# A change to a kernel

A Trainium2 kernel in Tile for eight cores. Each change is traced through the code before it is run; then its result is given, and at the end why.

## The inputs

From the reference program:

~~~python
kernel_name = 'mk_prb_d1_jaxref_r8_58ccf2'
~~~

The reference program's inputs, by name, type and shape, before any split over the cores:

~~~text
L0_attn_x: bfloat16 [2, 1024, 256]
L0_attn_W_q: bfloat16 [256, 256]
L0_attn_W_k: bfloat16 [256, 64]
L0_attn_W_v: bfloat16 [256, 64]
L0_attn_W_o: bfloat16 [256, 256]
L0_ffn_Wr: bfloat16 [256, 8]
L0_ffn_Wg: bfloat16 [8, 256, 256]
L0_ffn_Wu: bfloat16 [8, 256, 256]
L0_ffn_Wd: bfloat16 [8, 256, 256]
~~~

## The kernel

This version passes the check below.

~~~python
import math
import ml_dtypes
import numpy as np
import concourse.bass as bass
from concourse import mybir
BF = mybir.dt.bfloat16
F32 = mybir.dt.float32
ACT = mybir.ActivationFunctionType
ALU = mybir.AluOpType
AX = mybir.AxisListType
S = 1024
D = 256
NH = 16
NKV = 4
HD = 16
NE = 8
LIMIT = 7.0
EPS = 1e-5
def input_shard_spec():
    return {"L0_attn_x": ("core_a", None, None)}
def rope_tables():
    pos = np.arange(S, dtype=np.float64)
    half = HD // 2
    freq = 1.0 / 10000.0 ** (np.arange(half) / half)
    ang = pos[None, :] * freq[:, None]
    c = np.repeat(np.cos(ang), 2, axis=0)
    s = np.repeat(np.sin(ang), 2, axis=0)
    csk = np.tile(np.concatenate([c, s], 0), (4, 1))
    cos = np.tile(c, (8, 1))
    sin = np.tile(s, (8, 1))
    csk2 = np.concatenate([csk, csk], 1).astype(ml_dtypes.bfloat16)
    cs = np.stack([cos, sin], 1).astype(ml_dtypes.bfloat16)
    return csk2, cs
def kernel(tc, ins, outs):
    nc = tc.nc
    x_d = ins["L0_attn_x"]
    out_d = outs[0]
    csk_np, cs_np = rope_tables()
    csk_d = nc.inline_tensor(csk_np, name="rope_k")
    cs_d = nc.inline_tensor(cs_np, name="rope_q")
    id_d = nc.inline_tensor(np.eye(128).astype(ml_dtypes.bfloat16), name="ident128")
    from contextlib import ExitStack
    with ExitStack() as st:
        const = st.enter_context(tc.sbuf_pool(name="const", bufs=1))
        work = st.enter_context(tc.sbuf_pool(name="work", bufs=3))
        epool = st.enter_context(tc.sbuf_pool(name="epool", bufs=8))
        ps = st.enter_context(tc.psum_pool(name="ps", bufs=1))
        count = [0]
        def bank(b, shape, dt=F32):
            count[0] += 1
            return ps.tile(shape, dt, offset=2048 * b, name="ps%d" % count[0])
        x_sb = const.tile([128, 8, D], BF, name="x_sb")
        cs = const.tile([128, 2, 256], BF, name="cs")
        csk = const.tile([128, S], BF, name="csk")
        pid = nc.sync.partition_id()
        off = nc.sync.snap((pid % 4) * 256)
        def load_x(b, o):
            nc.sync.dma_start(out=x_sb[:, 2 * b:2 * b + 2, :], in_=x_d[0, bass.ds(o, 256), :].rearrange("(t p) d -> p t d", p=128))
        load_x(0, off)
        offs = [off] + [nc.sync.snap(((pid + b) % 4) * 256) for b in range(1, 4)]
        load_x(1, offs[1])
        nc.sync.dma_start(out=cs[:], in_=cs_d[:, :, bass.ds(off, 256)])
        nc.sync.dma_start(out=csk[:], in_=csk_d[:, bass.ds(off, S)])
        load_x(2, offs[2])
        load_x(3, offs[3])
        wq = const.tile([128, 2, D], BF, name="wq")
        wk = const.tile([128, 2, 64], BF, name="wk")
        wv = const.tile([128, 2, 64], BF, name="wv")
        wr = const.tile([128, 2, NE], BF, name="wr")
        wo = const.tile([128, 2, D], BF, name="wo")
        ident = const.tile([128, 128], BF, name="ident")
        kp = "(k p) n -> p k n"
        nc.scalar.dma_start(out=wq[:], in_=ins["L0_attn_W_q"].rearrange(kp, p=128))
        nc.scalar.dma_start(out=wk[:], in_=ins["L0_attn_W_k"].rearrange(kp, p=128))
        nc.scalar.dma_start(out=ident[:], in_=id_d[:, :])
        nc.scalar.dma_start(out=wv[:], in_=ins["L0_attn_W_v"].rearrange(kp, p=128))
        nc.scalar.dma_start(out=wr[:], in_=ins["L0_ffn_Wr"].rearrange(kp, p=128))
        wg = const.tile([128, NE, 2, D], BF, name="wg")
        wu = const.tile([128, NE, 2, D], BF, name="wu")
        wd = const.tile([128, NE, 2, D], BF, name="wd")
        ek = "e (k p) n -> p e k n"
        for e0 in range(0, NE, 2):
            for w, nm in ((wg, "L0_ffn_Wg"), (wu, "L0_ffn_Wu"), (wd, "L0_ffn_Wd")):
                nc.sync.dma_start(out=w[:, e0:e0 + 2], in_=ins[nm][e0:e0 + 2].rearrange(ek, p=128))
        nc.sync.dma_start(out=wo[:], in_=ins["L0_attn_W_o"].rearrange(kp, p=128))
        eps_t = const.tile([128, 1], F32, name="eps_t")
        ones = const.tile([128, 128], BF, name="ones")
        vaug = const.tile([128, 8, NKV, HD + 1], BF, name="vaug")
        wqa = const.tile([128, 2, NH, 2, HD], BF, name="wqa")
        wqb = const.tile([128, 2, NH, 2, HD], BF, name="wqb")
        wkx = const.tile([128, 2, NKV, 2, HD], BF, name="wkx")
        stats = const.tile([128, 8, 6], F32, name="stats")
        mv = const.tile([128, 8, 2], F32, name="mv")
        rstd = const.tile([128, 8], F32, name="rstd")
        nmr = const.tile([128, 8], F32, name="nmr")
        xn = const.tile([128, 8, D], BF, name="xn")
        xnT = const.tile([128, 2, S], BF, name="xnT")
        xT = const.tile([128, 2, 256], BF, name="xT")
        kk = const.tile([128, S], BF, name="kk")
        qq = const.tile([128, 4, 256], BF, name="qq")
        lg = const.tile([128, 2, NE], F32, name="lg")
        wgt = const.tile([128, 2, NE], BF, name="wgt")
        wbc = const.tile([128, NE, 256], BF, name="wbc")
        act_t = const.tile([128, 2, NE, 2, 128], BF, name="act_t")
        fin = const.tile([128, 2, D], BF, name="fin")
        attn = const.tile([128, 2, NH, HD], BF, name="attn")
        every = const.tile([128, 2, 8, D], BF, name="every")
        def prep_weights():
            nc.gpsimd.memset(eps_t[:], EPS)
            nc.gpsimd.memset(ones[:], 1.0)
            nc.gpsimd.memset(vaug[:, :, :, HD:HD + 1], 1.0)
            wqa_v = wqa[:].rearrange("p k h u d -> p (k h) u d")
            wq_h = wq[:].rearrange("p k (h d) -> p (k h) d", d=HD).unsqueeze(2).to_broadcast([128, 2 * NH, 2, HD])
            nc.scalar.copy(out=wqa_v, in_=wq_h)
            wqb_v = wqb[:].rearrange("p k h u (i two) -> p (k h) u i two", two=2)
            wq_p = wq[:].rearrange("p k (h i two) -> p (k h) i two", two=2, i=8)
            for u in range(2):
                nc.gpsimd.tensor_copy(out=wqb_v[:, :, u, :, 1], in_=wq_p[:, :, :, 0])
                nc.vector.tensor_scalar(out=wqb_v[:, :, u, :, 0], in0=wq_p[:, :, :, 1], scalar1=-1.0, scalar2=None, op0=ALU.mult)
            wkx_v = wkx[:].rearrange("p k h u d -> p (k h) u d")
            wkx_p = wkx[:].rearrange("p k h u (i two) -> p (k h) u i two", two=2)
            wk_h = wk[:].rearrange("p k (h d) -> p (k h) d", d=HD)
            wk_p = wk[:].rearrange("p k (h i two) -> p (k h) i two", two=2, i=8)
            nc.vector.tensor_copy(out=wkx_v[:, :, 0, :], in_=wk_h)
            nc.vector.tensor_scalar(out=wkx_p[:, :, 1, :, 0], in0=wk_p[:, :, :, 1], scalar1=-1.0, scalar2=None, op0=ALU.mult)
            nc.vector.tensor_copy(out=wkx_p[:, :, 1, :, 1], in_=wk_p[:, :, :, 0])
        def ln_stats(t):
            nc.vector.bn_stats(out=stats[:, t, :], in_=x_sb[:, t, :])
        def ln_aggr(t):
            nc.vector.bn_aggr(out=mv[:, t, :], in_=stats[:, t, :])
        def ln_sqrt(t0, t1):
            nc.scalar.activation(rstd[:, t0:t1], mv[:, t0:t1, 1], ACT.Sqrt, bias=eps_t[:], scale=1.0)
        def ln_rstd(t0, t1):
            nc.vector.reciprocal(rstd[:, t0:t1], rstd[:, t0:t1])
            nc.vector.scalar_tensor_tensor(nmr[:, t0:t1], mv[:, t0:t1, 0], -1.0, rstd[:, t0:t1], ALU.mult, ALU.mult)
        def ln_norm(eng, t):
            if eng is nc.scalar:
                eng.activation(xn[:, t, :], x_sb[:, t, :], ACT.Identity, bias=nmr[:, t:t + 1], scale=rstd[:, t:t + 1])
            else:
                eng.tensor_scalar(out=xn[:, t, :], in0=x_sb[:, t, :], scalar1=rstd[:, t:t + 1], scalar2=nmr[:, t:t + 1], op0=ALU.mult, op1=ALU.add)
        def transposes(b, dst, src, tiles, eng):
            n = len(tiles)
            pt = bank(b, [128, 2, n, 128], BF)
            for j, t in enumerate(tiles):
                for k in range(2):
                    nc.tensor.transpose(pt[:, k, j, :], src[:, t, k * 128:(k + 1) * 128], ident[:])
            view = pt[:].rearrange("p k t c -> p k (t c)")
            if eng is nc.scalar:
                eng.copy(out=dst, in_=view)
            else:
                eng.tensor_copy(out=dst, in_=view)
        def kproj(b, c0, n):
            pk = bank(b, [128, n])
            for k in range(2):
                nc.tensor.matmul(pk[:], wkx[:, k].rearrange("p h u d -> p (h u d)"), xnT[:, k, c0:c0 + n], start=(k == 0), stop=(k == 1))
            return lambda: nc.vector.tensor_tensor(kk[:, c0:c0 + n], pk[:], csk[:, c0:c0 + n], ALU.mult)
        def vproj(b, t0, n):
            pv = bank(b, [128, n, 64])
            for t in range(n):
                for k in range(2):
                    nc.tensor.matmul(pv[:, t, :], xnT[:, k, (t0 + t) * 128:(t0 + t + 1) * 128], wv[:, k, :], start=(k == 0), stop=(k == 1))
            return lambda: nc.scalar.copy(out=vaug[:, t0:t0 + n, :, 0:HD], in_=pv[:].rearrange("p t (g d) -> p t g d", d=HD))
        def qproj(b, h, second):
            pq = bank(b, [128, 4, 128])
            src = wqb if second else wqa
            for rep in range(4):
                for k in range(2):
                    lhsT = src[:, k, rep * 4:rep * 4 + 4].rearrange("p h u d -> p (h u d)")
                    nc.tensor.matmul(pq[:, rep, :], lhsT, xnT[:, k, h * 128:(h + 1) * 128], start=(k == 0), stop=(k == 1))
            q = work.tile([128, 4, 128], BF, tag="q%d" % second, bufs=2, name="q%d" % second)
            tab = cs[:, 1 if second else 0, h * 128:(h + 1) * 128].unsqueeze(1).to_broadcast([128, 4, 128])
            return q, lambda: nc.vector.tensor_tensor(q[:], pq[:], tab, ALU.mult)
        def qadd(h, qa, qb):
            nc.vector.tensor_tensor(qq[:, :, h * 128:(h + 1) * 128], qa[:], qb[:], ALU.add)
        def router_logits(b):
            prt = bank(b, [128, 3, NE])
            for t in range(2):
                for k in range(2):
                    nc.tensor.matmul(prt[:, t, :], xT[:, k, t * 128:(t + 1) * 128], wr[:, k, :], start=(k == 0), stop=(k == 1))
            for k in range(2):
                nc.tensor.matmul(prt[:, 2, :], ones[:], wr[:, k, :], start=(k == 0), stop=(k == 1))
            rt = const.tile([128, 3, NE], F32, name="rt")
            mx = const.tile([128, 2, 8], F32, name="mx")
            negm = const.tile([128, 2], F32, name="negm")
            nm1 = const.tile([128, 2], F32, name="nm1")
            nc.vector.tensor_copy(out=rt[:], in_=prt[:])
            nc.vector.tensor_scalar(out=negm[:], in0=mv[:, 0:2, 0], scalar1=-1.0, scalar2=None, op0=ALU.mult)
            for t in range(2):
                nc.vector.scalar_tensor_tensor(lg[:, t, :], rt[:, 2, :], negm[:, t:t + 1], rt[:, t, :], ALU.mult, ALU.add)
            nc.vector.tensor_tensor(lg[:], lg[:], rstd[:, 0:2].unsqueeze(2).to_broadcast([128, 2, NE]), ALU.mult)
            for t in range(2):
                nc.vector.max(out=mx[:, t, :], in_=lg[:, t, :])
            nc.vector.tensor_scalar(out=nm1[:], in0=mx[:, :, 0], scalar1=-1.0, scalar2=None, op0=ALU.mult)
            return mx, nm1
        def router_exp(nm1):
            ex = const.tile([128, 2, NE], F32, name="ex")
            for t in range(2):
                nc.scalar.activation(ex[:, t, :], lg[:, t, :], ACT.Exp, bias=nm1[:, t:t + 1], scale=1.0)
            return ex
        def router_weights(mx, ex):
            msk = const.tile([128, 2, NE], F32, name="msk")
            den2 = const.tile([128, 2], F32, name="den2")
            for t in range(2):
                nc.vector.scalar_tensor_tensor(msk[:, t, :], lg[:, t, :], mx[:, t, 1:2], ex[:, t, :], ALU.is_ge, ALU.mult)
            nc.vector.tensor_reduce(out=den2[:], in_=msk[:], axis=AX.X, op=ALU.add)
            nc.vector.reciprocal(den2[:], den2[:])
            nc.vector.tensor_tensor(wgt[:], msk[:], den2[:].unsqueeze(2).to_broadcast([128, 2, NE]), ALU.mult)
        def w_broadcast(b, e0):
            pw = bank(b, [128, 2, 256])
            for e in range(2):
                for t in range(2):
                    nc.tensor.matmul(pw[:, e, t * 128:(t + 1) * 128], wgt[:, t, e0 + e:e0 + e + 1].to_broadcast([128, 128]), ident[:], start=True, stop=True)
            nc.vector.tensor_scalar(out=wbc[:, e0:e0 + 2, :], in0=pw[:], scalar1=0.5, scalar2=None, op0=ALU.mult)
        def ffn_mm(p):
            h, e = divmod(p, NE)
            gu = bank(7, [128, 2, 2, 128])
            for m, w in enumerate((wg, wu)):
                for c in range(2):
                    for k in range(2):
                        nc.tensor.matmul(gu[:, m, c, :], w[:, e, k, c * 128:(c + 1) * 128], xnT[:, k, h * 128:(h + 1) * 128], start=(k == 0), stop=(k == 1))
            return gu
        def ffn_evac(p, gu):
            g = work.tile([128, 2, 2, 128], BF, tag="gu", name="gu_sb")
            nc.vector.tensor_copy(out=g[:], in_=gu[:])
            return g
        def ffn_tanh(g):
            t = work.tile([128, 2, 128], F32, tag="t", name="t")
            nc.scalar.activation(t[:], g[:, 0], ACT.Tanh, scale=0.5)
            return t
        def ffn_post(p, g, t, eng):
            h, e = divmod(p, NE)
            a = work.tile([128, 2, 128], BF, tag="a", name="a")
            nc.vector.scalar_tensor_tensor(a[:], t[:], 1.0, g[:, 0], ALU.add, ALU.mult)
            nc.vector.tensor_scalar(out=a[:], in0=a[:], scalar1=2 * LIMIT, scalar2=-2 * LIMIT, op0=ALU.min, op1=ALU.max)
            uw = work.tile([128, 2, 128], BF, tag="uw", name="uw")
            wb = wbc[:, e, h * 128:(h + 1) * 128].unsqueeze(1).to_broadcast([128, 2, 128])
            eng.tensor_tensor(uw[:], g[:, 1], wb, ALU.mult)
            eng.tensor_tensor(act_t[:, h, e], a[:], uw[:], ALU.mult)
        DS = D - HD
        def down(p, o):
            h, e = divmod(p, NE)
            for c in range(2):
                nc.tensor.matmul(o, act_t[:, h, e, c, :], wd[:, e, c, 0:DS], start=False, stop=True, skip_group_check=True)
        def scores(s):
            h, kt = divmod(s, 8)
            bufs = [bank(2 * ((2 * s + j) % 3), [128, 2, 512]) for j in range(2)]
            for g in range(4):
                p0 = 32 * g
                nc.tensor.matmul(bufs[g // 2][:, g % 2, :], kk[p0:p0 + 32, kt * 128:(kt + 1) * 128], qq[p0:p0 + 32, :, h * 128:(h + 1) * 128], start=True, stop=True)
            return bufs
        def expo(sc):
            e = epool.tile([128, 2, 4, 128], BF, tag="e", name="e")
            nc.scalar.activation(e[:].rearrange("p g r q -> p (g r q)"), sc[:].rearrange("p g q -> p (g q)"), ACT.Exp, scale=0.25)
            return e
        def av_step(step, e, av):
            kt, pair = divmod(step % 16, 2)
            for gi in range(2):
                g = 2 * pair + gi
                for rep in range(4):
                    hd = rep * 4 + g
                    nc.tensor.matmul(av[:, hd * (HD + 1):(hd + 1) * (HD + 1)], e[:, gi, rep, :], vaug[:, kt, g, :], start=(step % 16 == 0 and gi == 0 and rep == 0), stop=True, skip_group_check=True)
        NA = NH * (HD + 1)
        def attn_norm(h, av):
            view = av[:, 0:NA].rearrange("p (n d) -> p n d", d=HD + 1)
            rec = work.tile([128, NH], F32, tag="rec", name="rec")
            nc.vector.reciprocal(rec[:], view[:, :, HD])
            nc.vector.tensor_tensor(attn[:, h], view[:, :, 0:HD], rec[:].unsqueeze(2).to_broadcast([128, NH, HD]), ALU.mult)
        def attn_out(h, av, b1, b2):
            o = av[:, NA:512]
            def tail_columns():
                o2 = bank(b2, [128, HD])
                for e in range(NE):
                    for c in range(2):
                        nc.tensor.matmul(o2[:], act_t[:, h, e, c, :], wd[:, e, c, DS:D], start=(e == 0 and c == 0), stop=False)
                return o2
            o2 = tail_columns() if b1 != b2 else None
            pt = bank(b1, [128, 2, 128], BF)
            flat = attn[:, h].rearrange("p n d -> p (n d)")
            for k in range(2):
                nc.tensor.transpose(pt[:, k, :], flat[:, k * 128:(k + 1) * 128], ident[:])
            aT = work.tile([128, 2, 128], BF, tag="aT", name="aT")
            nc.vector.tensor_copy(out=aT[:], in_=pt[:])
            for k in range(2):
                nc.tensor.matmul(o, aT[:, k, :], wo[:, k, 0:DS], start=False, stop=True, skip_group_check=True)
            o2 = o2 or tail_columns()
            for k in range(2):
                nc.tensor.matmul(o2[:], aT[:, k, :], wo[:, k, DS:D], start=False, stop=(k == 1))
            nc.vector.tensor_tensor(fin[:, h, 0:DS], o, x_sb[:, h, 0:DS], ALU.add)
            nc.vector.tensor_tensor(fin[:, h, DS:D], o2[:], x_sb[:, h, DS:D], ALU.add)
        def exchange(h):
            with tc.collective(replica_groups=[list(range(8))], shared_outs=[every[:, h]], sems=1) as cc:
                (recv,) = cc.sems
                cc.remote_dma_broadcast_einops(every[:, h], fin[:, h], remote_sem=recv, repeat="R p f -> S p R f")
                cc.wait_inc(recv, 16, acquire=[every[:, h]])
            nc.sync.dma_start(out=out_d.rearrange("b (r t p) d -> t p (b r) d", p=128, t=2)[h], in_=every[:, h])
        E = mybir.EngineType
        with tc.manual_schedule(engines={E.PE, E.Activation, E.DVE, E.Pool}):
            prep_weights()
            ln_stats(0)
            ln_aggr(0)
            ln_sqrt(0, 1)
            ln_stats(1)
            ln_aggr(1)
            ln_rstd(0, 1)
            ln_norm(nc.vector, 0)
            transposes(4, xnT[:, :, 0:128], xn, [0], nc.scalar)
            ln_stats(2)
            ln_stats(3)
            k0 = kproj(5, 0, 128)
            qa, qam = qproj(6, 0, 0)
            qb, qbm = qproj(7, 0, 1)
            ln_aggr(2)
            ln_aggr(3)
            ln_sqrt(1, 4)
            k0()
            qam()
            ln_rstd(1, 4)
            for t in range(1, 4):
                ln_norm(nc.scalar, t)
            qbm()
            qadd(0, qa, qb)
            sc = scores(0)
            for t in range(4, 8):
                ln_stats(t)
            for t in range(4, 8):
                ln_aggr(t)
            ln_sqrt(4, 8)
            ln_rstd(4, 8)
            for t in range(4, 8):
                ln_norm(nc.gpsimd, t)
            transposes(4, xnT[:, :, 128:512], xn, [1, 2, 3], nc.vector)
            km = kproj(5, 128, 384)
            km()
            es = {}
            es[0] = expo(sc[0])
            vm = vproj(6, 0, 4)
            vm()
            qa, qam = qproj(7, 1, 0)
            qam()
            qb, qbm = qproj(6, 1, 1)
            qbm()
            qadd(1, qa, qb)
            es[1] = expo(sc[1])
            sc = scores(1)
            transposes(7, xT[:], x_sb, [0, 1], nc.vector)
            transposes(6, xnT[:, :, 512:1024], xn, [4, 5, 6, 7], nc.vector)
            mx, nm1 = router_logits(7)
            km = kproj(7, 512, 512)
            km()
            ex = router_exp(nm1)
            router_weights(mx, ex)
            vm = vproj(6, 4, 4)
            vm()
            gu = ffn_mm(0)
            g = ffn_evac(0, gu)
            t = ffn_tanh(g)
            pend = (0, g, t)
            w_broadcast(6, 0)
            w_broadcast(7, 2)
            w_broadcast(6, 4)
            w_broadcast(7, 6)
            sched = {w: w + 1 for w in range(0, 8)}
            sched.update({w: w for w in range(9, 16)})
            av = None
            done = 0
            for w in range(0, 16):
                if w > 0:
                    es[2 * w] = expo(sc[0])
                    if w == 8:
                        av_step(15, es[15], av)
                        attn_norm(0, av)
                    elif w != 9:
                        av_step(2 * w - 1, es[2 * w - 1], av)
                p = sched.get(w)
                gu = ffn_mm(p) if p is not None else None
                if pend is not None:
                    ffn_post(*pend, nc.gpsimd if pend[0] < 8 else nc.vector)
                if w > 0:
                    nsc = scores(w + 1) if w < 15 else None
                    es[2 * w + 1] = expo(sc[1])
                    sc = nsc
                if w == 0:
                    av = bank(6, [128, 512])
                    av_step(0, es[0], av)
                elif w == 8:
                    attn_out(0, av, 7, 7)
                    exchange(0)
                elif w == 9:
                    av = bank(6, [128, 512])
                    for s_ in (16, 17, 18):
                        av_step(s_, es[s_], av)
                else:
                    av_step(2 * w, es[2 * w], av)
                if pend is not None and w != 8:
                    down(pend[0], av[:, NA:512])
                held = pend if w == 8 else None
                if w == 9:
                    down(8, av[:, NA:512])
                if gu is not None:
                    g = ffn_evac(p, gu)
                    t = ffn_tanh(g)
                    pend = (p, g, t)
                else:
                    pend = None
            av_step(31, es[31], av)
            if pend is not None:
                ffn_post(*pend, nc.vector)
                down(pend[0], av[:, NA:512])
            attn_norm(1, av)
            attn_out(1, av, 0, 2)
            exchange(1)
~~~

## The check

Each version is built for the chip and then run in the instruction-level simulator with its race detector on. The run must end, and the outputs must be finite and agree with the reference within bounds. A version can fail by a data race, a semaphore race, a deadlock, NaN or inf, wrong values, a read of memory that it has not written, or a refusal by the build. The simulator fills memory that was never written with NaN and refuses most reads of bytes that still belong to an earlier tile. Tile gives a tile its slot at its first write; tiles of one tag take their slots in the order in which the code first writes them, while other ready work may be reordered; a deadlock over slots is found when the kernel is built. The race detector takes semaphore waits and drains, with what follows from them, as order. Queue order serves between TensorE's matmuls and transposes, except in the row-tile case below; on another engine it does not order a compute instruction's write after an earlier compute instruction's read, whatever the distance. It also counts as data races, when nothing orders them, two engines on one PSUM bank and 32-partition quadrant, reads included; two matmuls from different row tiles of one tiling mode into one bank and quadrant; and two Pool instructions in which different Q7 cores both read or both write the same 16 partitions, the cores being counted from each operand's start partition. A wait on an engine's compute instruction covers its earlier compute instructions. Most reads of SBUF or PSUM bytes last written under another tensor's name are refused, padding included.

## Change 1, to the kernel above

~~~diff
--- before.py
+++ after.py
@@ -42,8 +42,8 @@
     from contextlib import ExitStack
     with ExitStack() as st:
         const = st.enter_context(tc.sbuf_pool(name="const", bufs=1))
-        work = st.enter_context(tc.sbuf_pool(name="work", bufs=3))
-        epool = st.enter_context(tc.sbuf_pool(name="epool", bufs=8))
+        work = st.enter_context(tc.sbuf_pool(name="work", bufs=4))
+        epool = st.enter_context(tc.sbuf_pool(name="epool", bufs=14))
         ps = st.enter_context(tc.psum_pool(name="ps", bufs=1))
         count = [0]
         def bank(b, shape, dt=F32):
@@ -58,11 +58,10 @@
             nc.sync.dma_start(out=x_sb[:, 2 * b:2 * b + 2, :], in_=x_d[0, bass.ds(o, 256), :].rearrange("(t p) d -> p t d", p=128))
         load_x(0, off)
         offs = [off] + [nc.sync.snap(((pid + b) % 4) * 256) for b in range(1, 4)]
-        load_x(1, offs[1])
+        for b in range(1, 4):
+            load_x(b, offs[b])
         nc.sync.dma_start(out=cs[:], in_=cs_d[:, :, bass.ds(off, 256)])
         nc.sync.dma_start(out=csk[:], in_=csk_d[:, bass.ds(off, S)])
-        load_x(2, offs[2])
-        load_x(3, offs[3])
         wq = const.tile([128, 2, D], BF, name="wq")
         wk = const.tile([128, 2, 64], BF, name="wk")
         wv = const.tile([128, 2, 64], BF, name="wv")
@@ -84,7 +83,7 @@
                 nc.sync.dma_start(out=w[:, e0:e0 + 2], in_=ins[nm][e0:e0 + 2].rearrange(ek, p=128))
         nc.sync.dma_start(out=wo[:], in_=ins["L0_attn_W_o"].rearrange(kp, p=128))
         eps_t = const.tile([128, 1], F32, name="eps_t")
-        ones = const.tile([128, 128], BF, name="ones")
+        ones = const.tile([128, 512], BF, name="ones")
         vaug = const.tile([128, 8, NKV, HD + 1], BF, name="vaug")
         wqa = const.tile([128, 2, NH, 2, HD], BF, name="wqa")
         wqb = const.tile([128, 2, NH, 2, HD], BF, name="wqb")
@@ -108,6 +107,8 @@
         def prep_weights():
             nc.gpsimd.memset(eps_t[:], EPS)
             nc.gpsimd.memset(ones[:], 1.0)
+            junk = const.tile([128, 1], F32, name="junk")
+            nc.scalar.activation(junk[:], eps_t[:], ACT.Sqrt)
             nc.gpsimd.memset(vaug[:, :, :, HD:HD + 1], 1.0)
             wqa_v = wqa[:].rearrange("p k h u d -> p (k h) u d")
             wq_h = wq[:].rearrange("p k (h d) -> p (k h) d", d=HD).unsqueeze(2).to_broadcast([128, 2 * NH, 2, HD])
@@ -159,7 +160,7 @@
             for t in range(n):
                 for k in range(2):
                     nc.tensor.matmul(pv[:, t, :], xnT[:, k, (t0 + t) * 128:(t0 + t + 1) * 128], wv[:, k, :], start=(k == 0), stop=(k == 1))
-            return lambda: nc.scalar.copy(out=vaug[:, t0:t0 + n, :, 0:HD], in_=pv[:].rearrange("p t (g d) -> p t g d", d=HD))
+            return lambda: nc.vector.tensor_copy(out=vaug[:, t0:t0 + n, :, 0:HD], in_=pv[:].rearrange("p t (g d) -> p t g d", d=HD))
         def qproj(b, h, second):
             pq = bank(b, [128, 4, 128])
             src = wqb if second else wqa
@@ -178,7 +179,7 @@
                 for k in range(2):
                     nc.tensor.matmul(prt[:, t, :], xT[:, k, t * 128:(t + 1) * 128], wr[:, k, :], start=(k == 0), stop=(k == 1))
             for k in range(2):
-                nc.tensor.matmul(prt[:, 2, :], ones[:], wr[:, k, :], start=(k == 0), stop=(k == 1))
+                nc.tensor.matmul(prt[:, 2, :], ones[:, 0:128], wr[:, k, :], start=(k == 0), stop=(k == 1))
             rt = const.tile([128, 3, NE], F32, name="rt")
             mx = const.tile([128, 2, 8], F32, name="mx")
             negm = const.tile([128, 2], F32, name="negm")
@@ -205,15 +206,18 @@
             nc.vector.tensor_reduce(out=den2[:], in_=msk[:], axis=AX.X, op=ALU.add)
             nc.vector.reciprocal(den2[:], den2[:])
             nc.vector.tensor_tensor(wgt[:], msk[:], den2[:].unsqueeze(2).to_broadcast([128, 2, NE]), ALU.mult)
-        def w_broadcast(b, e0):
-            pw = bank(b, [128, 2, 256])
-            for e in range(2):
-                for t in range(2):
-                    nc.tensor.matmul(pw[:, e, t * 128:(t + 1) * 128], wgt[:, t, e0 + e:e0 + e + 1].to_broadcast([128, 128]), ident[:], start=True, stop=True)
-            nc.vector.tensor_scalar(out=wbc[:, e0:e0 + 2, :], in0=pw[:], scalar1=0.5, scalar2=None, op0=ALU.mult)
-        def ffn_mm(p):
+        w_dram = st.enter_context(tc.tile_pool(name="dram", bufs=1, space=bass.MemoryType.DRAM)).tile([NE, 256], BF, name="w_dram")
+        def w_broadcast(b):
+            pw = bank(b, [NE, 256])
+            for t in range(2):
+                nc.tensor.matmul(pw[:, t * 128:(t + 1) * 128], wgt[:, t, :], ident[:], start=True, stop=True)
+            wT = const.tile([NE, 256], BF, name="wT")
+            nc.vector.tensor_scalar(out=wT[:], in0=pw[:], scalar1=0.5, scalar2=None, op0=ALU.mult)
+            nc.sync.dma_start(out=w_dram[:, :], in_=wT[:])
+            nc.sync.dma_start(out=wbc[:], in_=w_dram[:, :].unsqueeze(0).to_broadcast([128, NE, 256]))
+        def ffn_mm(p, b=7):
             h, e = divmod(p, NE)
-            gu = bank(7, [128, 2, 2, 128])
+            gu = bank(b, [128, 2, 2, 128])
             for m, w in enumerate((wg, wu)):
                 for c in range(2):
                     for k in range(2):
@@ -296,116 +300,137 @@
         E = mybir.EngineType
         with tc.manual_schedule(engines={E.PE, E.Activation, E.DVE, E.Pool}):
             prep_weights()
+            warm = bank(0, [128, 512])
+            for _ in range(11):
+                nc.tensor.matmul(warm[:], ones[:, 0:128], ones[:], start=True, stop=True)
             ln_stats(0)
             ln_aggr(0)
             ln_sqrt(0, 1)
             ln_stats(1)
-            ln_aggr(1)
             ln_rstd(0, 1)
             ln_norm(nc.vector, 0)
             transposes(4, xnT[:, :, 0:128], xn, [0], nc.scalar)
+            ln_aggr(1)
             ln_stats(2)
+            ln_aggr(2)
             ln_stats(3)
+            ln_aggr(3)
+            ln_sqrt(1, 4)
+            ln_stats(4)
+            ln_rstd(1, 4)
+            for t in range(1, 4):
+                ln_norm(nc.scalar, t)
             k0 = kproj(5, 0, 128)
             qa, qam = qproj(6, 0, 0)
             qb, qbm = qproj(7, 0, 1)
-            ln_aggr(2)
-            ln_aggr(3)
-            ln_sqrt(1, 4)
+            ln_stats(5)
             k0()
-            qam()
-            ln_rstd(1, 4)
-            for t in range(1, 4):
-                ln_norm(nc.scalar, t)
-            qbm()
-            qadd(0, qa, qb)
-            sc = scores(0)
-            for t in range(4, 8):
-                ln_stats(t)
+            ln_stats(6)
+            ln_stats(7)
             for t in range(4, 8):
                 ln_aggr(t)
             ln_sqrt(4, 8)
+            transposes(4, xnT[:, :, 128:512], xn, [1, 2, 3], nc.scalar)
+            qam()
+            qbm()
+            qadd(0, qa, qb)
             ln_rstd(4, 8)
             for t in range(4, 8):
                 ln_norm(nc.gpsimd, t)
-            transposes(4, xnT[:, :, 128:512], xn, [1, 2, 3], nc.vector)
+            es = {}
+            sc = scores(0)
+            es[0] = expo(sc[0])
             km = kproj(5, 128, 384)
             km()
-            es = {}
-            es[0] = expo(sc[0])
             vm = vproj(6, 0, 4)
             vm()
-            qa, qam = qproj(7, 1, 0)
+            es[1] = expo(sc[1])
+            sc = scores(1)
+            transposes(7, xnT[:, :, 512:1024], xn, [4, 5, 6, 7], nc.vector)
+            km = kproj(6, 512, 512)
+            km()
+            es[2] = expo(sc[0])
+            gu = ffn_mm(0)
+            transposes(6, xT[:], x_sb, [0, 1], nc.vector)
+            g = ffn_evac(0, gu)
+            es[3] = expo(sc[1])
+            sc = scores(2)
+            mx, nm1 = router_logits(6)
+            t = ffn_tanh(g)
+            ex = router_exp(nm1)
+            p0 = (0, g, t)
+            vm = vproj(6, 4, 4)
+            vm()
+            gu = ffn_mm(1)
+            es[4] = expo(sc[0])
+            router_weights(mx, ex)
+            w_broadcast(6)
+            g = ffn_evac(1, gu)
+            qa, qam = qproj(6, 1, 0)
             qam()
+            es[5] = expo(sc[1])
+            sc = scores(3)
+            t = ffn_tanh(g)
+            p1 = (1, g, t)
             qb, qbm = qproj(6, 1, 1)
             qbm()
             qadd(1, qa, qb)
-            es[1] = expo(sc[1])
-            sc = scores(1)
-            transposes(7, xT[:], x_sb, [0, 1], nc.vector)
-            transposes(6, xnT[:, :, 512:1024], xn, [4, 5, 6, 7], nc.vector)
-            mx, nm1 = router_logits(7)
-            km = kproj(7, 512, 512)
-            km()
-            ex = router_exp(nm1)
-            router_weights(mx, ex)
-            vm = vproj(6, 4, 4)
-            vm()
-            gu = ffn_mm(0)
-            g = ffn_evac(0, gu)
-            t = ffn_tanh(g)
-            pend = (0, g, t)
-            w_broadcast(6, 0)
-            w_broadcast(7, 2)
-            w_broadcast(6, 4)
-            w_broadcast(7, 6)
-            sched = {w: w + 1 for w in range(0, 8)}
-            sched.update({w: w for w in range(9, 16)})
+            gu = ffn_mm(2)
+            evac = (2, gu)
             av = None
-            done = 0
-            for w in range(0, 16):
-                if w > 0:
-                    es[2 * w] = expo(sc[0])
-                    if w == 8:
-                        av_step(15, es[15], av)
-                        attn_norm(0, av)
-                    elif w != 9:
-                        av_step(2 * w - 1, es[2 * w - 1], av)
-                p = sched.get(w)
-                gu = ffn_mm(p) if p is not None else None
-                if pend is not None:
-                    ffn_post(*pend, nc.gpsimd if pend[0] < 8 else nc.vector)
-                if w > 0:
-                    nsc = scores(w + 1) if w < 15 else None
-                    es[2 * w + 1] = expo(sc[1])
-                    sc = nsc
-                if w == 0:
+            todo = list(range(6))
+            posts = [p0, p1]
+            downs = []
+            for w in range(3, 16):
+                es[2 * w] = expo(sc[0])
+                if w == 3:
                     av = bank(6, [128, 512])
-                    av_step(0, es[0], av)
-                elif w == 8:
+                elif w == 9:
+                    attn_norm(0, av)
+                eng = nc.vector if w in (10, 11, 12, 15) else nc.gpsimd
+                for item in posts:
+                    ffn_post(*item, eng)
+                    downs.append(item[0])
+                posts = []
+                if evac is not None:
+                    g = ffn_evac(*evac)
+                if w == 10:
+                    av = bank(6, [128, 512])
+                if w != 9:
+                    for s_ in todo[:3]:
+                        av_step(s_, es[s_], av)
+                    todo = todo[3:]
+                if w == 15:
+                    gu = ffn_mm(15, 0)
+                nsc = scores(w + 1) if w < 15 else None
+                es[2 * w + 1] = expo(sc[1])
+                sc = nsc
+                if evac is not None:
+                    posts.append((evac[0], g, ffn_tanh(g)))
+                todo += [2 * w, 2 * w + 1]
+                if w not in (8, 9):
+                    for s_ in todo[:2]:
+                        av_step(s_, es[s_], av)
+                    todo = todo[2:]
+                while downs and (downs[0] < 8) == (w < 10) and w != 9:
+                    down(downs.pop(0), av[:, NA:512])
+                if w == 9:
+                    while downs and downs[0] < 8:
+                        down(downs.pop(0), av[:, NA:512])
                     attn_out(0, av, 7, 7)
                     exchange(0)
-                elif w == 9:
-                    av = bank(6, [128, 512])
-                    for s_ in (16, 17, 18):
-                        av_step(s_, es[s_], av)
+                if w < 15:
+                    gu = ffn_mm(w)
+                    evac = (w, gu)
                 else:
-                    av_step(2 * w, es[2 * w], av)
-                if pend is not None and w != 8:
-                    down(pend[0], av[:, NA:512])
-                held = pend if w == 8 else None
-                if w == 9:
-                    down(8, av[:, NA:512])
-                if gu is not None:
-                    g = ffn_evac(p, gu)
-                    t = ffn_tanh(g)
-                    pend = (p, g, t)
-                else:
-                    pend = None
-            av_step(31, es[31], av)
-            if pend is not None:
-                ffn_post(*pend, nc.vector)
-                down(pend[0], av[:, NA:512])
+                    evac = (15, gu)
+            for s_ in todo:
+                av_step(s_, es[s_], av)
+            g = ffn_evac(*evac)
+            t = ffn_tanh(g)
             attn_norm(1, av)
-            attn_out(1, av, 0, 2)
+            for item in posts + [(15, g, t)]:
+                ffn_post(*item, nc.vector)
+                down(item[0], av[:, NA:512])
+            attn_out(1, av, 4, 2)
             exchange(1)
~~~

### Trace

1. Hunks in order.
 - Pools: `work` goes to 4 buffers and `epool` to 14.
 - Loads: x blocks 1 to 3 are issued before `cs` and `csk`.
 - `ones` becomes [128, 512]; `junk` and a Sqrt activation enter `prep_weights`.
 - `vproj` evacuates on VectorE; the router slices `ones[:, 0:128]`.
 - `w_broadcast(b)` now goes PSUM, `wT`, `w_dram`, `wbc`; `ffn_mm` takes a bank.
 - Schedule: 11 warm matmuls in bank 0, a reordered prologue, a loop from w=3 to 15 with lists `todo`, `posts`, `downs` and `evac`, and `attn_out(1, av, 4, 2)`.

2. Loads and space. The same `offs[b]` values feed the same slices of `x_sb`, and `cs`/`csk` keep their offsets. Growth per partition is 6 × 2 KiB for `e`, 768 B for `ones`, a few KiB in `work`, and the small new tiles `junk` and `wT`. The three weight tiles take 24 KiB and `every` 8 KiB, so the total is far below 208 KiB.

3. `junk`. `nc.scalar.activation(junk[:], eps_t[:], ACT.Sqrt)` reads `eps_t`, which the Pool memset two lines above writes under that name. The input is positive, and nothing reads `junk`. No NaN comes from it.

4. Warm matmuls. Both operands are `ones`, fully set by memset. The output is [128, 512] F32, exactly one bank. Does `scores(0)` in bank 0 race with them, since it uses 32-row tiles? Its operands come from `k0()` and `qadd(0, qa, qb)` on VectorE, and those wait for `kproj`/`qproj` matmuls issued after the warm ones. A wait on a PE instruction covers the earlier ones, so the order exists.

5. `vproj` on VectorE reads F32 PSUM and writes bf16 SBUF columns 0:HD. Column HD comes from the Pool memset. VectorE may read PSUM, and the one input is legal.

6. `w_broadcast(6)`. `wgt[:, t, :]` is lhsT [128, 8] and `ident` is rhs [128, 128], so the output is [8, 128] at partitions 0 to 7. Value: pw[e, t·128+q] = wgt[q, t, e]. The second `start=True` clears bits of the bank but not data, as the Trainium skill's PSUM page states, and no column accumulates twice. `wT` = 0.5·pw in bf16, the same rounding as the old `wbc`. The store fills all of `w_dram` [8, 256]; the load broadcasts it to [128, 8, 256], matching `wbc[:, e, token]`.
 Is the DRAM read ordered behind the DRAM write? Two DMAs on one queue are not ordered by the queue, as the Trainium skill's DMA page warns. Here `w_dram` is a tile of a DRAM pool, so its read-after-write is tracked and receives a semaphore wait. A repeated source is allowed; the destination names each element once.

7. Prologue data. `ln_sqrt(1, 4)` follows aggregates 1, 2, 3; `ln_sqrt(4, 8)` follows 4 to 7, whose stats precede them. `ln_rstd` precedes each norm. Transposes of [1, 2, 3] follow the scalar norms, and those of [4..7] follow the Pool norms. `scores(0)` needs kk 0:128 (`k0`) and `qadd(0)`; `scores(1..3)` need kk up to 512, written by the `kproj(5, 128, 384)` evacuation. `scores(4)`, first issued at w=3, needs `kproj(6, 512, 512)`, already evacuated. `scores(8)` needs `qadd(1)`, also before the loop.

8. Prologue banks. Bank 4: two transposes, each evacuated, then `scores(1)[0]` (2·(2%3)=4, banks 4 and 5). Bank 5's `km()` comes before it. Bank 6: qproj, vproj, kproj, xT, router, vproj, `pw`, qproj, qproj, `av`; each evacuation line stands before the next writer. Bank 7: qproj with `qbm`, transposes, gu 0, gu 1, gu 2, with evacuations between; gu 2 is evacuated at w=3 before `ffn_mm(3)`. No tile's first write stands ahead of the previous occupant's last read, so the in-order engines have no cycle.

9. Score banks. `scores(1)[1]` returns to bank 0 after `es[0]`; `scores(2)` uses 2 (after `es[1]`) and 4 (after `es[2]`); `scores(3)` uses 0 and 2 after `es[3]` and `es[4]`. At w=3 `scores(4)` uses 4 (after `es[5]`) and 0 (after `es[6]`). At w=15, `scores(15)` holds banks 0/1 and 2/3. `es[30]` reads the first before `ffn_mm(15, 0)`, and `es[31]` reads the second before `tail_columns` takes bank 2. Bank 4's last use is `scores(14)[1]`, read by `es[29]`.

10. `todo` by hand.
 - w=3: steps 0,1,2, then 3,4, leaving 5,6,7.
 - w=4: 5,6,7, then 8,9.
 - w=5 to 7: 10 to 15 in pairs.
 - w=8 and 9: none; 16 to 19 pile up.
 - w=10: 16,17,18 then 19,20, leaving 21.
 - w=11: 21, then 22,23; thereafter pairs, ending with 30,31 at w=15.

 Steps 0 and 16 come first in their banks and carry `start`. Slots: `es[14]` at w=7 reuses slot 0, whose step 0 ran at w=3; `es[30]` reuses `es[16]`, consumed at w=10. No deadlock over 14 slots.

11. `posts` and `downs`. w=3: posts 0,1, downs 0,1, evacuation of 2, then `ffn_mm(3)`. w=4: post and down 2. w=8: post and down 6, evacuation of 7, `ffn_mm(8)`. w=9: post 7, evacuation of 8, down 7 inside the w==9 block, then `attn_out(0)` with all eight experts in. w=10: new `av`, step 16 first, then down 8, as (8<8)==(10<10) holds. w=15: post and down 13, evacuation of 14; the tail does 14 and 15 before `attn_out(1)`. Could `tail_columns` read an unwritten `act_t`? All e=0..7 of each half are posted first. At most two `gu` tiles are pending beside a new one, within four buffers.

12. Does `attn_norm(0, av)` at w=9 meet `down` in bank 6? VectorE reads columns 0:272 and PE writes 272:512. It is one PSUM tile, and Tile serializes same-bank pairs of two engines within a tensor. The final `attn_norm(1)` before downs 14 and 15 falls under the same rule. Half 0's columns are complete, as step 15 ran at w=7. Downs follow the `start` in their bank, so first writes overwrite and later ones add.

13. Exchange(0) moves to w=9 after both `fin` writes. Nothing that produces `fin[:, 0]` on any core depends on work after its exchange, so a wait there cannot circle. Pool posts at w=13,14 have only SBUF operands.

14. Weighing. No fault was found in banks, slots, accumulation or values. The riskiest new access is the `w_dram` round trip, closed by `w_dram` being a tile of a tracked DRAM pool, written by the line `nc.sync.dma_start(out=w_dram[:, :], in_=wT[:])` before its read. The remaining doubt is the builder's treatment of the DRAM tile view. The forecast is a pass.

Verdict before the run: it passes the check (chance of passing: 84 in 100).

### Result

The version passed the check.

## Why change 1 passed

A near version read memory that it had not written, or went out of bounds:

~~~text
concourse.bass_interp.WorkerFailure: Worker process crashed during simulation: 1 (exit code 1), 2 (exit code 1), 3 (exit code 1), 4 (exit code 1), 5 (exit code 1), 6 (exit code 1), 7 (exit code 1), 8 (exit code 1)
Worker 1 raised RuntimeError: Attempt to read data for psum tensor ps54_885 (id: 54) accessed memory that's potentially conflicting with
- ps28_444 (line 51, id: 28)
(The other workers' errors are in this exception's `raised`, and on stderr.)
~~~

From that version to this one:

~~~diff
--- before.py
+++ after.py
@@ -395,7 +395,10 @@
                 if evac is not None:
                     g = ffn_evac(*evac)
-                for s_ in todo[:3]:
-                    av_step(s_, es[s_], av)
-                todo = todo[3:]
+                if w == 10:
+                    av = bank(6, [128, 512])
+                if w != 9:
+                    for s_ in todo[:3]:
+                        av_step(s_, es[s_], av)
+                    todo = todo[3:]
                 if w == 15:
                     gu = ffn_mm(15, 0)
@@ -405,6 +408,4 @@
                 if evac is not None:
                     posts.append((evac[0], g, ffn_tanh(g)))
-                if w == 10:
-                    av = bank(6, [128, 512])
                 todo += [2 * w, 2 * w + 1]
                 if w not in (8, 9):
@@ -412,6 +413,4 @@
                         av_step(s_, es[s_], av)
                     todo = todo[2:]
-                if w == 8:
-                    pass
                 while downs and (downs[0] < 8) == (w < 10) and w != 9:
                     down(downs.pop(0), av[:, NA:512])
~~~

The likeliest place to break was the change of accumulator between the two halves. Step 16 alone of its half has `start=(step % 16 == 0 ...)` true, so it must be the first write into the new `av`. `if w == 10:` / `av = bank(6, [128, 512])` now stands before that trip's `todo[:3]`, and `if w != 9:` keeps 16 and 17 out of the old tile. At w=10 the new tile takes 16, 17, 18, then 19, 20, then `down(8)`.

The near version had no `if w != 9:`, and its `if w == 10:` / `av = bank(6, [128, 512])` stood after that trip's `todo[:3]`. Steps 16 and 17 ran at w=9, and 18 and 19 at w=10, all into the first `av`. The new tile then began with step 20, which has no `start`. Counting `bank` calls in that order makes the first `av` ps28 and the second ps54, the pair in the message. The message names no instruction; likely step 20's accumulating matmul was the read.

The rule is the check's: most reads of bytes last written under another tensor's name are refused. The PSUM page adds that a matmul without `first_mm` adds where the bit is set. On that page, step 16's start at w=9 would also have cleared the bits under half 0's columns 272:512 before `down(7)`.

On a chip. No chip run of this version is shown, and a pass in the simulator leaves that open.

The trace in hindsight. The forecast was right. The deciding work is step 10's count, w=10 taking 16,17,18 then 19,20, with "Steps 0 and 16 come first in their banks and carry `start`", together with step 11's "new `av`, step 16 first, then down 8". Recounted, both hold.

One step has a false detail: step 3 puts the `eps_t` memset two lines above the Sqrt activation, but it stands three lines above, with the `ones` memset and the `junk` tile between. Nothing turns on it.

Step 14 ranked the `w_dram` round trip as the riskiest access, although the near version fell at the accumulator change, which steps 10 and 11 had already closed. Its doubt about the builder's treatment of the DRAM tile view rested on unseen builder behaviour; the pass settles it for the check. The pass also bears out step 6's tracked ordering of the DRAM write and read there. No second fault was named.

To carry over. When a software-pipelined loop defers accumulation steps through a list and swaps the PSUM tile between groups, list which steps each trip pops and check that the step carrying `start` is the new tile's first write and that no later-group step reaches the old tile.
